# A change to a kernel

A Trainium2 kernel in Tile for eight cores. Each change is traced through the code before it is run; then its result is given, and at the end why.

## The kernel

This version passes the check below. Parts that the changes do not touch are left out, as marked.

~~~python
import ml_dtypes
import numpy as np
from contextlib import ExitStack
import concourse.bass as bass
from concourse import mybir
from concourse.libnrt import PhysicalAddress, get_dma_mask_from_physical, logical_to_physical_core_id
F32 = mybir.dt.float32
BF = mybir.dt.bfloat16
U32 = mybir.dt.uint32
AF = mybir.ActivationFunctionType
ALU = mybir.AluOpType
AX = mybir.AxisListType
PE = mybir.EngineType.PE
ACT = mybir.EngineType.Activation
SP = mybir.EngineType.SP
DVE = mybir.EngineType.DVE
POOL = mybir.EngineType.Pool
NEG = -1e30
def input_shard_spec():
    return {
        "x": (("core_a", "core_b"), None, None),
        "ctx_1024": (("core_a", "core_b"), None, None),
    }
def _const_ident():
    return np.eye(128, dtype=np.float32).astype(ml_dtypes.bfloat16)
def _const_bf():
    k = np.arange(128)[:, None]
    q = np.arange(128)[None, :]
    utri = (k <= q).astype(np.float32)
    ones = np.ones((128, 128), np.float32)
    iota = np.tile(np.arange(1, 129, dtype=np.float32)[None, :], (128, 1))
    iota8 = np.tile(np.arange(8, dtype=np.float32)[None, :], (128, 1))
    even = ((np.arange(128) // 16) % 2 == 0).astype(np.float32)[:, None]
    return np.concatenate([utri, ones, iota, iota8, even, 1.0 - even], axis=1).astype(ml_dtypes.bfloat16)
def _const_mask():
    m = np.zeros((2, 128, 4, 256), np.float32)
    p = np.arange(128)
    for h in range(2):
        for t in range(2):
            qpos = ((3 - t) if h else t) * 128 + p
            for kb in range(4):
                kpos = kb * 128 + p
                m[h, :, kb, t * 128:(t + 1) * 128] = np.where(kpos[:, None] > qpos[None, :], NEG, 0.0)
    return m.reshape(2, 128, 1024).astype(ml_dtypes.bfloat16)
def kernel(tc, ins, outs):
    nc = tc.nc
    out = outs[0]
    V, S, T, G, P = nc.vector, nc.scalar, nc.tensor, nc.gpsimd, nc.sync
    id_d = nc.inline_tensor(_const_ident(), name="cident")
    cb_d = nc.inline_tensor(_const_bf(), name="cbf")
    cm_d = nc.inline_tensor(_const_mask(), name="cmask")
    with ExitStack() as es:
        sb = es.enter_context(tc.sbuf_pool(name="sb", bufs=1))
        wk = es.enter_context(tc.sbuf_pool(name="wk", bufs=2))
        order = ExitStack()
        es.enter_context(order)
        order.enter_context(tc.manual_schedule(engines={PE, ACT, SP}))
        pools = ExitStack()
        cur = {}
        def phase(name, n_big, n_sm):
            pools.close()
            cur["p"] = pools.enter_context(tc.psum_pool(name=name, bufs=1, reuse_waits="tile"))
            cur["n"] = (n_big, n_sm)
        def sm(name, dt=F32):
            return cur["p"].tile([128, 512 if dt is F32 else 1024], dt, name=name, tag="sm", bufs=cur["n"][1])
        def big(name):
            return cur["p"].tile([128, 2, 512], F32, name=name, tag="big", bufs=cur["n"][0])
        phase("psA", 0, 8)
        x = ins["x"]
        ctx = ins["ctx_1024"]
        def wview(key):
            return ins[key].rearrange("(c p) n -> p c n", p=128)
        def wtile(nm):
            return sb.tile([128, 2, 256], BF, name=nm)
        zz = sb.tile([128, 512], BF, name="zz")
        V.memset(zz[:], 0.0)
        def warm(n, w=512):
            pz = sm("pz")
            for _ in range(n):
                T.matmul(pz[:, 0:w], lhsT=zz[:, 0:128], rhs=zz[:, 0:w], start=True, stop=True, skip_group_check=True)
        warm(8)
        xs = sb.tile([128, 4, 256], BF, name="xs")
        P.dma_start(out=xs[:], in_=x[0, :, :].rearrange("(t p) n -> p t n", p=128))
        ident = sb.tile([128, 128], BF, name="ident")
        S.dma_start(out=ident[:], in_=id_d[:, :])
        wk1, wq1, wv1, wo1 = wtile("wk1"), wtile("wq1"), wtile("wv1"), wtile("wo1")
        S.dma_start(out=wk1[:], in_=wview("L0_attn_Wk"))
        S.dma_start(out=wq1[:], in_=wview("L0_attn_Wq"))
        S.preload_act_table_set("natural_log_exp_and_others")
        brow1 = sb.tile([6, 128], BF, name="brow1")
        for i, key in enumerate(("L0_attn_bk", "L0_attn_bq", "L0_attn_bv")):
            G.dma_start(out=brow1[2 * i:2 * i + 2, :], in_=ins[key].rearrange("(a b) -> a b", b=128))
        h_t = T.partition_id() % 2
        h_g = G.partition_id() % 2
        mask = sb.tile([128, 4, 256], BF, name="mask")
        G.dma_start(out=mask[:], in_=cm_d[bass.ds(h_g, 1), :, :].rearrange("a p (k n) -> (a p) k n", k=4))
        P.dma_start(out=wv1[:], in_=wview("L0_attn_Wv"))
        P.dma_start(out=wo1[:], in_=wview("L0_attn_Wo"))
        cs = sb.tile([128, 4, 256], BF, name="cs")
        P.dma_start(out=cs[:], in_=ctx[0, :, :].rearrange("(t p) n -> p t n", p=128))
        cb = sb.tile([128, 394], BF, name="cb")
        P.dma_start(out=cb[:], in_=cb_d[:, :])
        utri = cb[:, 0:128]
        ones = cb[:, 128:256]
        iota = cb[:, 256:384]
        iota8 = cb[:, 384:392]
        xw = sb.tile([128, 4, 2, 256], BF, name="xw")
        for i, key in enumerate(("L0_xattn_Wk", "L0_xattn_Wv", "L0_xattn_Wq", "L0_xattn_Wo")):
            P.dma_start(out=xw[:, i], in_=wview(key))
        brow2 = sb.tile([76, 128], BF, name="brow2")
        r = 0
        brofs = {}
        for key, n in (("L0_xattn_bk", 2), ("L0_xattn_bq", 2), ("L0_ffn_bs1", 8)):
            G.dma_start(out=brow2[r:r + n, :], in_=ins[key].rearrange("(a b) -> a b", b=128))
            brofs[key] = r
            r += n
        G.dma_start(out=brow2[r:r + 64, :], in_=ins["L0_ffn_b1"].rearrange("e (a b) -> (e a) b", b=128))
        brofs["L0_ffn_b1"] = r
        nb2 = r + 64
        xo = sb.tile([128, 2, 256], BF, name="xo")
        for t in range(2):
            G.dma_start(out=xo[:, t, :], in_=x[0, bass.ds(h_g * ((3 - 2 * t) * 128) + t * 128, 128), :])
        bo_b = sb.tile([128, 256], BF, name="bo_b")
        G.dma_start(out=bo_b[:], in_=ins["L0_attn_bo"].rearrange("(a n) -> a n", a=1).to_broadcast([128, 256]))
        orow = sb.tile([1, 3 * 256 + 8], BF, name="orow")
        for i, key in enumerate(("L0_xattn_bv", "L0_xattn_bo", "L0_ffn_bs2")):
            G.dma_start(out=orow[:, i * 256:(i + 1) * 256], in_=ins[key].rearrange("(a b) -> a b", a=1))
        G.dma_start(out=orow[:, 768:776], in_=ins["L0_ffn_gate_b"].rearrange("(a b) -> a b", a=1))
        gw = sb.tile([128, 2, 8], BF, name="gw")
        P.dma_start(out=gw[:], in_=wview("L0_ffn_gate_w"))
        b2 = sb.tile([8, 256], BF, name="b2")
        P.dma_start(out=b2[:], in_=ins["L0_ffn_b2"][:, :])
        ws1 = sb.tile([128, 2, 1024], BF, name="ws1")
        ws2 = sb.tile([128, 8, 256], BF, name="ws2")
        w1 = []
        w2 = []
        def moe_weight_loads(after):
            V.tensor_copy(out=ws1[0:1, 0, 0:1], in_=after)
            P.dma_start(out=ws1[:], in_=wview("L0_ffn_ws1"))
            P.dma_start(out=ws2[:], in_=ins["L0_ffn_ws2"].rearrange("(m p) n -> p m n", p=128))
            for e2 in range(4):
                a = sb.tile([128, 2, 2, 1024], BF, name=f"w1_{e2}")
                P.dma_start(out=a[:], in_=ins["L0_ffn_w1"][2 * e2:2 * e2 + 2].rearrange("e (c p) n -> p e c n", p=128))
                b = sb.tile([128, 2, 8, 256], BF, name=f"w2_{e2}")
                P.dma_start(out=b[:], in_=ins["L0_ffn_w2"][2 * e2:2 * e2 + 2].rearrange("e (m p) n -> p e m n", p=128))
                w1.extend([a[:, 0], a[:, 1]])
                w2.extend([b[:, 0], b[:, 1]])
        eps = sb.tile([128, 1], F32, name="eps")
        V.memset(eps[:], 1e-5)
        recv = sb.tile([128, 2, 2, 4, 256], BF, name="recv")
        V.memset(recv[:], 0.0)
        VE = sb.tile([128, 4, 257], BF, name="VE")
        V.memset(VE[:, :, 256:257], 1.0)
        V2 = sb.tile([128, 3, 16, 17], BF, name="V2")
        V.memset(V2[:, :, :, 16:17], 1.0)
        eo = sb.tile([128, 2], F32, name="eo")
        V.tensor_copy(out=eo[:], in_=cb[:, 392:394])
        xob = sb.tile([128, 2, 256], F32, name="xob")
        G.tensor_tensor(out=xob[:], in0=xo[:], in1=bo_b[:].unsqueeze(1).to_broadcast([128, 2, 256]), op=ALU.add)
        xT = sb.tile([128, 2, 512], BF, name="xT")
        for c in range(2):
            pt = sm("pt_x", BF)
            for t in range(4):
                T.transpose(pt[:, t * 128:(t + 1) * 128], xs[:, t, c * 128:(c + 1) * 128], ident[:])
            (S.copy if c else V.tensor_copy)(out=xT[:, c, :], in_=pt[:, 0:512])
        bcol1 = sb.tile([128, 6], F32, name="bcol1")
        pt = sm("pt_b1", BF)
        T.transpose(pt[:, 0:6], brow1[:, :], ident[0:6, 0:6])
        V.tensor_copy(out=bcol1[:], in_=pt[:, 0:6])
        KT = sb.tile([128, 2, 512], BF, name="KT")
        QT = sb.tile([128, 2, 256], BF, name="QT")
        VT = sb.tile([128, 2, 512], BF, name="VT")
        def proj512(w, dst, b0):
            for m in range(2):
                pk = sm("pk")
                for c in range(2):
                    T.matmul(pk[:], lhsT=w[:, c, m * 128:(m + 1) * 128], rhs=xT[:, c, :], start=c == 0, stop=c == 1)
                if m == 0:
                    V.tensor_scalar(out=dst[:, 0, :], in0=pk[:], scalar1=bcol1[:, b0:b0 + 1], scalar2=None, op0=ALU.add)
                else:
                    S.activation(out=dst[:, 1, :], in_=pk[:], func=AF.Identity, bias=bcol1[:, b0 + 1:b0 + 2])
        def blk(t):
            return h_t * ((3 - 2 * t) * 128) + t * 128
        proj512(wk1, KT, 0)
        for m in range(2):
            pq = sm("pq")
            for t in range(2):
                for c in range(2):
                    T.matmul(pq[:, t * 128:(t + 1) * 128], lhsT=wq1[:, c, m * 128:(m + 1) * 128],
                             rhs=xT[:, c, bass.ds(blk(t), 128)], start=c == 0, stop=c == 1)
            if m == 0:
                V.tensor_scalar(out=QT[:, 0, :], in0=pq[:, 0:256], scalar1=bcol1[:, 2:3], scalar2=None, op0=ALU.add)
            else:
                S.activation(out=QT[:, 1, :], in_=pq[:, 0:256], func=AF.Identity, bias=bcol1[:, 3:4])
        PT = sb.tile([128, 4, 256], BF, name="PT")
        for kb in range(4):
            if kb % 2 == 0:
                sc = sm("sc")
            o = sc[:, (kb % 2) * 256:(kb % 2) * 256 + 256]
            for m in range(2):
                T.matmul(o, lhsT=KT[:, m, kb * 128:(kb + 1) * 128], rhs=QT[:, m, :], start=m == 0, stop=False)
            T.matmul(o, lhsT=ident[:], rhs=mask[:, kb, :], start=False, stop=True)
            if kb % 2:
                S.activation(out=PT[:, kb - 1:kb + 1, :].rearrange("p k n -> p (k n)"), in_=sc[:], func=AF.Exp,
                             scale=1.0 / 16)
        cT = sb.tile([128, 2, 384], BF, name="cT")
        xwT = sb.tile([128, 4, 2, 256], BF, name="xwT")
        K2f = sb.tile([128, 2, 384], BF, name="K2f")
        K2 = [sb.tile([128, 2, 384], BF, name=f"K2_{par}") for par in range(2)]
        bcol = sb.tile([128, nb2], F32, name="bcol")
        def bc(key, i):
            o = brofs[key] + i
            return bcol[:, o:o + 1]
        def xw_transpose(i, eng):
            pt = sm("pt_w", BF)
            for ec in range(2):
                for fc in range(2):
                    o = ec * 256 + fc * 128
                    T.transpose(pt[:, o:o + 128], xw[:, i, fc, ec * 128:(ec + 1) * 128], ident[:])
            (V.tensor_copy if eng is V else S.copy)(out=xwT[:, i].rearrange("p c n -> p (c n)"), in_=pt[:, 0:512])
        proj512(wv1, VT, 4)
        for c in range(2):
            pt = sm("pt_c", BF)
            for t in range(3):
                T.transpose(pt[:, t * 128:(t + 1) * 128],
                            cs[:].rearrange("p t n -> p (t n)")[:, bass.ds(2 * blk(t) + c * 128, 128)], ident[:])
            V.tensor_copy(out=cT[:, c, :], in_=pt[:, 0:384])
        xw_transpose(0, V)
        xw_transpose(1, S)
        for t in range(4):
            if t % 2 == 0:
# ... lines 232 to 235 left out
            if t % 2:
                (S.copy if t == 3 else V.tensor_copy)(out=VE[:, t - 1:t + 1, 0:256],
                                                      in_=pv[:].rearrange("p (t n) -> p t n", t=2))
        pt = sm("pt_b", BF)
        T.transpose(pt[:, 0:nb2], brow2[:, :], ident[0:nb2, 0:nb2])
        V.tensor_copy(out=bcol[:], in_=pt[:, 0:nb2])
        for m in range(2):
            pk = sm("pk2")
            for c in range(2):
                T.matmul(pk[:, 0:384], lhsT=xwT[:, 0, c, m * 128:(m + 1) * 128], rhs=cT[:, c, :], start=c == 0, stop=c == 1)
            S.activation(out=K2f[:, m, :], in_=pk[:, 0:384], func=AF.Identity, bias=bc("L0_xattn_bk", m))
            for par in range(2):
                V.tensor_scalar(out=K2[par][:, m, :], in0=K2f[:, m, :], scalar1=eo[:, par:par + 1], scalar2=None, op0=ALU.mult)
        def ln_stats(xin, pfx):
            st = wk.tile([128, 6], F32, name="st", tag=f"st{pfx}")
            V.bn_stats(out=st[:], in_=xin)
            mv = wk.tile([128, 2], F32, name="mv", tag=f"mv{pfx}")
            V.bn_aggr(out=mv[:], in_=st[:])
            ln = wk.tile([128, 1], F32, name="ln", tag=f"ln{pfx}")
            S.activation(out=ln[:], in_=mv[:, 1:2], func=AF.Ln, bias=eps[:])
            rs = wk.tile([128, 1], F32, name="rs", tag=f"rs{pfx}")
            S.activation(out=rs[:], in_=ln[:], func=AF.Exp, scale=-0.5)
            return mv, rs
        def ln_apply(eng, o, xin, mv, rs):
            eng.tensor_scalar(out=o, in0=xin, scalar1=mv[:, 0:1], scalar2=rs[:], op0=ALU.subtract, op1=ALU.mult)
        x1f = sb.tile([128, 2, 256], F32, name="x1f")
        x1l = sb.tile([128, 2, 256], BF, name="x1l")
        x1b = sb.tile([128, 2, 256], BF, name="x1b")
        rsum = sb.tile([128, 66], F32, name="rsum")
        def self_pv(q, probs, ri, eng):
            po = sm("po")
            for k in range(4):
                T.matmul(po[:, 0:257], lhsT=probs(k), rhs=VE[:, k, :], start=k == 0, stop=k == 3)
            V.reciprocal(out=ri, in_=po[:, 256:257])
            xp = wk.tile([128, 256], F32, name="xp")
            V.scalar_tensor_tensor(out=xp[:], in0=po[:, 0:256], scalar=ri, in1=xob[:, q, :], op0=ALU.mult, op1=ALU.add)
            mv, rs = ln_stats(xp[:], "a")
            ln_apply(V, x1b[:, q, :], xp[:], mv, rs)
            ln_apply(eng, x1f[:, q, :], xp[:], mv, rs)
            eng.tensor_tensor(out=x1l[:, q, :], in0=x1f[:, q, :], in1=x1b[:, q, :], op=ALU.subtract)
        xw_transpose(2, S)
        for t in range(3):
            if t % 2 == 0:
                pv = sm("pv3")
            o = pv[:, (t % 2) * 256:(t % 2) * 256 + 256]
            for c in range(2):
                T.matmul(o, lhsT=cT[:, c, t * 128:(t + 1) * 128], rhs=xwT[:, 1, c, :], start=c == 0, stop=False)
            T.matmul(o, lhsT=ones[0:1, :], rhs=orow[:, 0:256], start=False, stop=True)
            if t == 1:
                S.copy(out=V2[:, 0:2, :, 0:16], in_=pv[:].rearrange("p (t h d) -> p t h d", d=16, t=2))
        S.copy(out=V2[:, 2, :, 0:16], in_=pv[:, 0:256].rearrange("p (h d) -> p h d", d=16))
        for q in range(2):
            self_pv(q, lambda k: PT[:, k, q * 128:(q + 1) * 128], rsum[:, 64 + q:65 + q], G)
        xw_transpose(3, V)
        moe_weight_loads(bcol[0:1, 0:1])
        def transpose256(src, name, pool=sb):
            dst = pool.tile([128, 2, 256], BF, name=name)
            for t in range(2):
                pt = sm("pt_" + name, BF)
                for c in range(2):
                    T.transpose(pt[:, c * 128:(c + 1) * 128], src[:, t, c * 128:(c + 1) * 128], ident[:])
                V.tensor_copy(out=dst[:, :, t * 128:(t + 1) * 128], in_=pt[:, 0:256].rearrange("p (c n) -> p c n", c=2))
            return dst
        Q2 = sb.tile([128, 2, 256], BF, name="Q2")
        def project_q2(x1T):
            for m in range(2):
                pq = sm("pq2")
                for c in range(2):
                    T.matmul(pq[:, 0:256], lhsT=xwT[:, 2, c, m * 128:(m + 1) * 128], rhs=x1T[:, c, :], start=c == 0, stop=c == 1)
                if m == 0:
                    V.tensor_scalar(out=Q2[:, m, :], in0=pq[:, 0:256], scalar1=bc("L0_xattn_bq", m), scalar2=None, op0=ALU.add)
                else:
                    S.activation(out=Q2[:, m, :], in_=pq[:, 0:256], func=AF.Identity, bias=bc("L0_xattn_bq", m))
        project_q2(transpose256(x1b, "x1T"))
        phase("psB", 2, 2)
        units = []
        for c in range(2):
            units += [("own", c, par, gp) for par in range(2) for gp in range(2)] + [("nbr", c, 0, gp) for gp in range(2)]
        pps = {}
        AC = {}
        def scores(u):
            kind, c, par, gp = units[u]
            s2 = big("sc2")
            if kind == "own":
                for gi in range(2):
                    g = gp * 2 + gi
                    rows = slice(32 * g, 32 * g + 32)
                    for kb in range(2):
                        T.matmul(s2[:, gi, kb * 256:(kb + 1) * 256], lhsT=K2[par][rows, c, kb * 128:(kb + 1) * 128],
                                 rhs=Q2[rows, c, :], start=True, stop=True, tile_position=(32 * g, 0))
                pp = wk.tile([128, 2, 2, 256], BF, name="pp", tag="pp", bufs=4)
                S.activation(out=pp[:].rearrange("p a b n -> p a (b n)"), in_=s2[:], func=AF.Exp, scale=0.25)
            else:
                for gi in range(2):
                    g = gp * 2 + gi
                    rows = slice(32 * g, 32 * g + 32)
                    for pa in range(2):
                        T.matmul(s2[:, gi, pa * 128:(pa + 1) * 128], lhsT=K2[pa][rows, c, 256:384],
                                 rhs=Q2[rows, c, 128:256], start=True, stop=True, tile_position=(32 * g, 0))
                pp = wk.tile([128, 2, 2, 128], BF, name="pn", tag="pn", bufs=3)
                S.activation(out=pp[:].rearrange("p a b n -> p a (b n)"), in_=s2[:, :, 0:256], func=AF.Exp, scale=0.25)
            pps[u] = pp
        def pv_unit(u):
            kind, c, par, gp = units[u]
            pp = pps[u]
            if (c, 0) not in AC:
                for q in range(2):
                    AC[c, q] = [sm("AC")[:, 0:272].rearrange("p (a h d) -> p a h d", a=2, h=8), True]
            def mm(q, a, hh, lhsT, kb, last):
                t = AC[c, q]
                T.matmul(t[0][:, a, hh, :], lhsT=lhsT, rhs=V2[:, kb, c * 8 + hh, :], start=t[1], stop=last, skip_group_check=True)
                t[1] = False
            if kind == "own":
                for q in range(2):
                    for gi in range(2):
                        hh = (gp * 2 + gi) * 2 + par
                        for kb in range(2):
                            w = pp[:, gi, kb, q * 128:(q + 1) * 128]
                            if kb == q:
                                mm(q, 0, hh, w, kb, True)
                            mm(q, 1, hh, w, kb, kb == 1 and q == 0)
            else:
                for gi in range(2):
                    for pa in range(2):
                        mm(1, 1, (gp * 2 + gi) * 2 + pa, pp[:, gi, pa, :], 2, True)
        tO = sb.tile([128, 2, 2, 2, 128], BF, name="tO")
        def combine(c, q):
            t = AC[c, q][0]
            i = 16 * (2 * c + q)
            rr = rsum[:, i:i + 16].rearrange("p (a h) -> p a h", a=2)
            V.reciprocal(out=rr, in_=t[:, :, :, 16])
            V.tensor_tensor(out=tO[:, q, c].rearrange("p a (h d) -> p a h d", d=16), in0=t[:, :, :, 0:16],
                            in1=rr.unsqueeze(3).to_broadcast([128, 2, 8, 16]), op=ALU.mult)
        OT = sb.tile([128, 2, 2, 128], BF, name="OT")
        po2 = []
        def out_transpose(c, q, eng):
            pt = big("pt_o")[:, 0, :]
            for a in range(2):
                T.matmul(pt[:, 0:128], lhsT=tO[:, q, c, a, :], rhs=ident[:], start=a == 0, stop=a == 1)
            (S.copy if eng is S else V.tensor_copy)(out=OT[:, q, c, :], in_=pt[:, 0:128])
        def out_start():
            for q in range(2):
                po2.append(cur["p"].tile([128, 256], F32, name="po2", tag=f"po2_{q}", bufs=1))
                T.matmul(po2[q][:], lhsT=ident[:], rhs=x1b[:, q, :], start=True, stop=False)
                T.matmul(po2[q][:], lhsT=ident[:], rhs=x1l[:, q, :], start=False, stop=False)
                T.matmul(po2[q][:], lhsT=ones[0:1, :], rhs=orow[:, 256:512], start=False, stop=False)
        def out_proj(c, q):
            T.matmul(po2[q][:], lhsT=OT[:, q, c, :], rhs=xwT[:, 3, c, :], start=False, stop=c == 1)
        for u in range(2):
            scores(u)
        for u in range(len(units)):
            kind, c, par, gp = units[u]
            if u + 2 < len(units):
                scores(u + 2)
            pv_unit(u)
            if kind == "own" and (par, gp) == (1, 1):
                combine(c, 0)
            if kind == "nbr" and gp == 1:
                combine(c, 1)
            if u == 7:
                out_start()
        x2f = sb.tile([128, 2, 256], F32, name="x2f")
        x2l = sb.tile([128, 2, 256], BF, name="x2l")
        x2b = sb.tile([128, 2, 256], BF, name="x2b")
        for q in range(2):
            out_transpose(0, q, S)
        for q in range(2):
            out_proj(0, q)
        for q in range(2):
            out_transpose(1, q, S)
            out_proj(1, q)
        sts = []
        for q in range(2):
            mv, rs = ln_stats(po2[q][:], "b")
            ln_apply(V, x2b[:, q, :], po2[q][:], mv, rs)
            sts.append((mv, rs))
        S.preload_act_table_set("gelu_and_others")
        phase("psC", 0, 6)
        def gate(x2T_, pool, eng):
            pg = sm("pg")
            for t in range(2):
                o = pg[:, t * 8:(t + 1) * 8]
                for c in range(2):
                    T.matmul(o, lhsT=x2T_[:, c, t * 128:(t + 1) * 128], rhs=gw[:, c, :], start=c == 0, stop=False)
                T.matmul(o, lhsT=ones[0:1, :], rhs=orow[:, 768:776], start=False, stop=True)
            lg = pool.tile([128, 2, 8], F32, name="lg")
            V.tensor_copy(out=lg[:].rearrange("p t e -> p (t e)"), in_=pg[:, 0:16])
            mx = pool.tile([128, 2, 8], F32, name="mx")
            ix = pool.tile([128, 2, 8], U32, name="ix")
            for t in range(2):
                V.max(out=mx[:, t, :], in_=lg[:, t, :])
                V.max_index(out=ix[:, t, :], in_max=mx[:, t, :], in_values=lg[:, t, :])
            ixf = pool.tile([128, 2, 2], F32, name="ixf")
            V.tensor_copy(out=ixf[:], in_=ix[:, :, 0:2])
            oh = pool.tile([128, 2, 2, 8], F32, name="oh")
            for t in range(2):
                V.tensor_tensor(out=oh[:, t], in0=iota8.unsqueeze(1).to_broadcast([128, 2, 8]),
                                in1=ixf[:, t, :].unsqueeze(2).to_broadcast([128, 2, 8]), op=ALU.is_equal)
            Mb = pool.tile([128, 2, 8], BF, name="Mb")
            V.tensor_tensor(out=Mb[:], in0=oh[:, :, 0, :], in1=oh[:, :, 1, :], op=ALU.add)
            df = pool.tile([128, 2], F32, name="df")
            eng.tensor_tensor(out=df[:], in0=mx[:, :, 0], in1=mx[:, :, 1], op=ALU.subtract)
            th = pool.tile([128, 2], F32, name="th")
            S.activation(out=th[:], in_=df[:], func=AF.Tanh, scale=0.5)
            wt = pool.tile([128, 2, 2], F32, name="wt")
            eng.tensor_scalar(out=wt[:, :, 0], in0=th[:], scalar1=0.5, scalar2=0.5, op0=ALU.mult, op1=ALU.add)
            eng.tensor_scalar(out=wt[:, :, 1], in0=th[:], scalar1=-0.5, scalar2=0.5, op0=ALU.mult, op1=ALU.add)
            ohw = pool.tile([128, 2, 2, 8], F32, name="ohw")
            for t in range(2):
                eng.tensor_tensor(out=ohw[:, t], in0=oh[:, t], in1=wt[:, t, :].unsqueeze(2).to_broadcast([128, 2, 8]), op=ALU.mult)
            Cf = pool.tile([128, 2, 8], F32, name="Cf")
            eng.tensor_tensor(out=Cf[:], in0=ohw[:, :, 0, :], in1=ohw[:, :, 1, :], op=ALU.add)
            Cb = pool.tile([128, 2, 8], BF, name="Cb")
            eng.tensor_copy(out=Cb[:], in_=Cf[:])
            return Mb, Cf, Cb
        x2T = transpose256(x2b, "x2T")
        Mb, Cf, Cb = gate(x2T, sb, G)
        for q in range(2):
            ln_apply(V, x2f[:, q, :], po2[q][:], *sts[q])
            G.tensor_tensor(out=x2l[:, q, :], in0=x2f[:, q, :], in1=x2b[:, q, :], op=ALU.subtract)
        yac = cur["p"].tile([128, 512], F32, name="yac")
        ptb = cur["p"].tile([128, 512], F32, name="ptb")
        yacc = [yac[:, t * 256:(t + 1) * 256] for t in range(2)]
        hs = sb.tile([128, 8, 256], BF, name="hs")
        def shared1(half):
            for bk in range(2):
                ph = sm("phs")
                for mi in range(2):
                    m = 4 * half + 2 * bk + mi
                    for c in range(2):
                        T.matmul(ph[:, mi * 256:(mi + 1) * 256], lhsT=ws1[:, c, m * 128:(m + 1) * 128], rhs=x2T[:, c, :],
                                 start=c == 0, stop=c == 1)
                for mi in range(2):
                    m = 4 * half + 2 * bk + mi
                    S.activation(out=hs[:, m, :], in_=ph[:, mi * 256:(mi + 1) * 256], func=AF.Gelu,
                                 bias=bc("L0_ffn_bs1", m))
        shared1(0)
        shared1(1)
        pp_ = sm("ppos")
        T.matmul(pp_[:, 0:16], lhsT=utri, rhs=Mb[:].rearrange("p t e -> p (t e)"), start=True, stop=False)
        T.matmul(pp_[:, 8:16], lhsT=ones, rhs=Mb[:, 0, :], start=False, stop=True)
        rcl = sb.tile([128, 66], F32, name="rcl")
        G.tensor_scalar(out=rcl[:], in0=rsum[:], scalar1=1e-30, scalar2=1e20, op0=ALU.max, op1=ALU.min)
        rbad = sb.tile([128, 66], BF, name="rbad")
        V.tensor_tensor(out=rbad[:], in0=rcl[:], in1=rsum[:], op=ALU.not_equal)
        T.matmul(pp_[0:1, 32:98], lhsT=ones[:, 0:1], rhs=rbad[:], start=True, stop=True)
        for t in range(2):
            T.matmul(pp_[0:1, 128:136], lhsT=ones[:, 0:1], rhs=Mb[:, t, :], start=t == 0, stop=t == 1)
        vpos = sb.tile([128, 16], F32, name="vpos")
        V.tensor_tensor(out=vpos[:], in0=pp_[:, 0:16], in1=Mb[:].rearrange("p t e -> p (t e)"), op=ALU.mult)
        Pe = sb.tile([128, 8, 2, 128], BF, name="Pe")
        PeW = sb.tile([128, 8, 2, 128], BF, name="PeW")
        for e in range(8):
            for t in range(2):
                V.tensor_scalar(out=Pe[:, e, t, :], in0=iota, scalar1=vpos[:, t * 8 + e:t * 8 + e + 1], scalar2=None,
                                op0=ALU.is_equal)
                G.tensor_scalar(out=PeW[:, e, t, :], in0=iota, scalar1=vpos[:, t * 8 + e:t * 8 + e + 1],
                                scalar2=Cf[:, t, e:e + 1], op0=ALU.is_equal, op1=ALU.mult)
        flf = sb.tile([1, 16], F32, name="flf")
        V.memset(flf[:], 0.0)
        V.tensor_reduce(out=flf[:, 1:2], in_=pp_[0:1, 32:98], op=ALU.add, axis=AX.X)
        V.tensor_copy(out=flf[:, 2:10], in_=pp_[0:1, 128:136])
        V.tensor_reduce(out=flf[:, 0:1], in_=pp_[0:1, 128:136], op=ALU.max, axis=AX.X)
        V.tensor_scalar(out=flf[:, 0:1], in0=flf[:, 0:1], scalar1=128.0, scalar2=0.0, op0=ALU.subtract, op1=ALU.max)
        V.tensor_tensor(out=flf[:, 0:1], in0=flf[:, 0:1], in1=flf[:, 1:2], op=ALU.add)
        fl = sb.tile([1, 16], mybir.dt.int32, name="fl")
        V.tensor_copy(out=fl[:], in_=flf[:])
# ... lines 503 to 509 left out
        CT = sb.tile([8, 2, 128], BF, name="CT")
# ... lines 511 to 513 left out
        def dispatch(e, Pe=hot):
            pgx = sm("pgx")
            for c in range(2):
                for t in range(2):
                    T.matmul(pgx[:, c * 128:(c + 1) * 128], lhsT=x2b[:, t, c * 128:(c + 1) * 128], rhs=Pe[e, t],
                             start=t == 0, stop=t == 1)
            XT[e] = wk.tile([128, 2, 128], BF, name="XT", tag="XT", bufs=2)
            V.tensor_copy(out=XT[e][:].rearrange("p c n -> p (c n)"), in_=pgx[:, 0:256])
        def slots_t(e, PeW=hotw):
            o = ptb[:, (e % 2) * 256:(e % 2) * 256 + 256]
            for t in range(2):
                T.matmul(o[:, t * 128:(t + 1) * 128], lhsT=PeW[e, t], rhs=ident[:], start=True, stop=True)
            PTe[e] = wk.tile([128, 256], BF, name="PTe", tag="PTe", bufs=3)
            V.tensor_copy(out=PTe[e][:], in_=o)
        def first(e):
            hT[e] = wk.tile([128, 8, 128], BF, name="hT", tag="hT", bufs=2)
# ... lines 530 to 540 left out
        def second(e):
            py = sm("py")
            for m in range(8):
                T.matmul(py[:, 0:256], lhsT=hT[e][:, m, :], rhs=w2[e][:, m, :], start=m == 0, stop=m == 7)
            Y[e] = wk.tile([128, 256], BF, name="Y", tag="Y", bufs=2)
            V.tensor_copy(out=Y[e][:], in_=py[:, 0:256])
        def scatter(e):
            for t in range(2):
                T.matmul(yacc[t], lhsT=PTe[e][:, t * 128:(t + 1) * 128], rhs=Y[e][:], start=False, stop=e == 7,
                         skip_group_check=True)
# ... lines 551 to 574 left out
        def more_slots(e):
            vp2 = slow.tile([128, 2], F32, name="vp2")
# ... lines 577 to 579 left out
            pe2 = slow.tile([128, 1, 2, 128], BF, name="pe2")
            pw2 = slow.tile([128, 1, 2, 128], BF, name="pw2")
# ... lines 582 to 590 left out
        def safe_path():
            for q in range(2):
# ... lines 593 to 598 left out
                mxs = slow.tile([128, 1], F32, name="mxs")
                V.tensor_reduce(out=mxs[:], in_=s[:], op=ALU.max, axis=AX.X)
                nms = slow.tile([128, 1], F32, name="nms")
                V.tensor_scalar(out=nms[:], in0=mxs[:], scalar1=-1.0 / 16, scalar2=None, op0=ALU.mult)
                p = slow.tile([128, 512], BF, name="p_self")
# ... lines 604 to 607 left out
                pT = slow.tile([128, 4, 128], BF, name="pT_self")
                V.tensor_copy(out=pT[:].rearrange("p k n -> p (k n)"), in_=pt[:, 0:512])
                ri = slow.tile([128, 1], F32, name="ri_self")
                self_pv(q, lambda k: pT[:, k, :], ri[:], V)
            project_q2(transpose256(x1b, "x1T_s", slow))
            Os = slow.tile([128, 2, 256], BF, name="Os")
            for q in range(2):
                nk = 2 + q
                for hd in range(16):
# ... lines 617 to 623 left out
                    mx2 = slow.tile([128, 2], F32, name="mx2")
                    nm2 = slow.tile([128, 2], F32, name="nm2")
                    l2 = slow.tile([128, 2], F32, name="l2")
                    pr = [slow.tile([128, 128], F32, name="p_own"), slow.tile([128, 384], F32, name="p_win")]
# ... lines 628 to 638 left out
                    w = slow.tile([128, 384], BF, name="w_x")
# ... lines 640 to 643 left out
                    wT = slow.tile([128, 384], BF, name="wT_x")
# ... lines 645 to 651 left out
            acc = slow.tile([128, 2, 256], F32, name="acc")
# ... lines 653 to 664 left out
            hsl = slow.tile([128, 8, 256], BF, name="hsl")
            CTs = slow.tile([8, 2, 128], BF, name="CTs")
# ... lines 667 to 692 left out
        mine = [sb.tile([128, 256], BF, name=f"mine{t}") for t in range(2)]
        def final_norm():
            st = [wk.tile([128, 6], F32, name="st", tag="stc") for t in range(2)]
            mv = [wk.tile([128, 2], F32, name="mv", tag="mvc") for t in range(2)]
            ln = [wk.tile([128, 1], F32, name="ln", tag="lnc") for t in range(2)]
            rs = [wk.tile([128, 1], F32, name="rs", tag="rsc") for t in range(2)]
# ... lines 699 to 707 left out
        order.enter_context(tc.manual_schedule(engines={PE, ACT, SP, DVE}))
# ... lines 709 to 726 left out
                def phys(r):
                    return logical_to_physical_core_id(arm.logical - rank + r, arm.node_id_4, trn_type="TRN2")
# ... lines 729 to 744 left out
~~~

## The check

Each version is built for the chip and then run in the instruction-level simulator with its race detector on. The run must end, and the outputs must be finite and agree with the reference within bounds. A version can fail by a data race, a semaphore race, a deadlock, NaN or inf, wrong values, a read of memory that it has not written, or a refusal by the build. The simulator fills memory that was never written with NaN and refuses most reads of bytes that still belong to an earlier tile. Tile gives a tile its slot at its first write; tiles of one tag take their slots in the order in which the code first writes them, while other ready work may be reordered; a deadlock over slots is found when the kernel is built.

## Change 1, to the kernel above

~~~diff
--- before.py
+++ after.py
@@ -84,22 +84,25 @@
         ident = sb.tile([128, 128], BF, name="ident")
         S.dma_start(out=ident[:], in_=id_d[:, :])
         wk1, wq1, wv1, wo1 = wtile("wk1"), wtile("wq1"), wtile("wv1"), wtile("wo1")
+        S.dma_start(out=wq1[:], in_=wview("L0_attn_Wq"))
         S.dma_start(out=wk1[:], in_=wview("L0_attn_Wk"))
-        S.dma_start(out=wq1[:], in_=wview("L0_attn_Wq"))
         S.preload_act_table_set("natural_log_exp_and_others")
         brow1 = sb.tile([6, 128], BF, name="brow1")
-        for i, key in enumerate(("L0_attn_bk", "L0_attn_bq", "L0_attn_bv")):
-            G.dma_start(out=brow1[2 * i:2 * i + 2, :], in_=ins[key].rearrange("(a b) -> a b", b=128))
+        def brow_load(i):
+            key = ("L0_attn_bk", "L0_attn_bq", "L0_attn_bv")[i]
+            P.dma_start(out=brow1[2 * i:2 * i + 2, :], in_=ins[key].rearrange("(a b) -> a b", b=128))
+        brow_load(1)
+        brow_load(0)
         h_t = T.partition_id() % 2
         h_g = G.partition_id() % 2
         mask = sb.tile([128, 4, 256], BF, name="mask")
         G.dma_start(out=mask[:], in_=cm_d[bass.ds(h_g, 1), :, :].rearrange("a p (k n) -> (a p) k n", k=4))
         P.dma_start(out=wv1[:], in_=wview("L0_attn_Wv"))
+        brow_load(2)
         P.dma_start(out=wo1[:], in_=wview("L0_attn_Wo"))
         cs = sb.tile([128, 4, 256], BF, name="cs")
         P.dma_start(out=cs[:], in_=ctx[0, :, :].rearrange("(t p) n -> p t n", p=128))
         cb = sb.tile([128, 394], BF, name="cb")
-        P.dma_start(out=cb[:], in_=cb_d[:, :])
         utri = cb[:, 0:128]
         ones = cb[:, 128:256]
         iota = cb[:, 256:384]
@@ -107,6 +110,8 @@
         xw = sb.tile([128, 4, 2, 256], BF, name="xw")
         for i, key in enumerate(("L0_xattn_Wk", "L0_xattn_Wv", "L0_xattn_Wq", "L0_xattn_Wo")):
             P.dma_start(out=xw[:, i], in_=wview(key))
+            if i == 1:
+                P.dma_start(out=cb[:], in_=cb_d[:, :])
         brow2 = sb.tile([76, 128], BF, name="brow2")
         r = 0
         brofs = {}
@@ -181,7 +186,6 @@
                     S.activation(out=dst[:, 1, :], in_=pk[:], func=AF.Identity, bias=bcol1[:, b0 + 1:b0 + 2])
         def blk(t):
             return h_t * ((3 - 2 * t) * 128) + t * 128
-        proj512(wk1, KT, 0)
         for m in range(2):
             pq = sm("pq")
             for t in range(2):
@@ -192,6 +196,7 @@
                 V.tensor_scalar(out=QT[:, 0, :], in0=pq[:, 0:256], scalar1=bcol1[:, 2:3], scalar2=None, op0=ALU.add)
             else:
                 S.activation(out=QT[:, 1, :], in_=pq[:, 0:256], func=AF.Identity, bias=bcol1[:, 3:4])
+        proj512(wk1, KT, 0)
         PT = sb.tile([128, 4, 256], BF, name="PT")
         for kb in range(4):
             if kb % 2 == 0:
@@ -236,26 +241,21 @@
             if t % 2:
                 (S.copy if t == 3 else V.tensor_copy)(out=VE[:, t - 1:t + 1, 0:256],
                                                       in_=pv[:].rearrange("p (t n) -> p t n", t=2))
-        pt = sm("pt_b", BF)
-        T.transpose(pt[:, 0:nb2], brow2[:, :], ident[0:nb2, 0:nb2])
-        V.tensor_copy(out=bcol[:], in_=pt[:, 0:nb2])
-        for m in range(2):
-            pk = sm("pk2")
-            for c in range(2):
-                T.matmul(pk[:, 0:384], lhsT=xwT[:, 0, c, m * 128:(m + 1) * 128], rhs=cT[:, c, :], start=c == 0, stop=c == 1)
-            S.activation(out=K2f[:, m, :], in_=pk[:, 0:384], func=AF.Identity, bias=bc("L0_xattn_bk", m))
-            for par in range(2):
-                V.tensor_scalar(out=K2[par][:, m, :], in0=K2f[:, m, :], scalar1=eo[:, par:par + 1], scalar2=None, op0=ALU.mult)
-        def ln_stats(xin, pfx):
+        def ln_moments(xin, pfx):
             st = wk.tile([128, 6], F32, name="st", tag=f"st{pfx}")
             V.bn_stats(out=st[:], in_=xin)
             mv = wk.tile([128, 2], F32, name="mv", tag=f"mv{pfx}")
             V.bn_aggr(out=mv[:], in_=st[:])
+            return mv
+        def ln_rstd(mv, pfx):
             ln = wk.tile([128, 1], F32, name="ln", tag=f"ln{pfx}")
             S.activation(out=ln[:], in_=mv[:, 1:2], func=AF.Ln, bias=eps[:])
             rs = wk.tile([128, 1], F32, name="rs", tag=f"rs{pfx}")
             S.activation(out=rs[:], in_=ln[:], func=AF.Exp, scale=-0.5)
-            return mv, rs
+            return rs
+        def ln_stats(xin, pfx):
+            mv = ln_moments(xin, pfx)
+            return mv, ln_rstd(mv, pfx)
         def ln_apply(eng, o, xin, mv, rs):
             eng.tensor_scalar(out=o, in0=xin, scalar1=mv[:, 0:1], scalar2=rs[:], op0=ALU.subtract, op1=ALU.mult)
         x1f = sb.tile([128, 2, 256], F32, name="x1f")
@@ -273,7 +273,24 @@
             ln_apply(V, x1b[:, q, :], xp[:], mv, rs)
             ln_apply(eng, x1f[:, q, :], xp[:], mv, rs)
             eng.tensor_tensor(out=x1l[:, q, :], in0=x1f[:, q, :], in1=x1b[:, q, :], op=ALU.subtract)
+        pt = sm("pt_b", BF)
+        T.transpose(pt[:, 0:nb2], brow2[:, :], ident[0:nb2, 0:nb2])
+        V.tensor_copy(out=bcol[:], in_=pt[:, 0:nb2])
+        def k2_proj(m, eng):
+            pk = sm("pk2")
+            for c in range(2):
+                T.matmul(pk[:, 0:384], lhsT=xwT[:, 0, c, m * 128:(m + 1) * 128], rhs=cT[:, c, :], start=c == 0, stop=c == 1)
+            S.activation(out=K2f[:, m, :], in_=pk[:, 0:384], func=AF.Identity, bias=bc("L0_xattn_bk", m))
+            for par in range(2):
+                eng.tensor_scalar(out=K2[par][:, m, :], in0=K2f[:, m, :], scalar1=eo[:, par:par + 1], scalar2=None,
+                                  op0=ALU.mult)
+        k2_proj(0, V)
+        for q in range(2):
+            self_pv(q, lambda k: PT[:, k, q * 128:(q + 1) * 128], rsum[:, 64 + q:65 + q], G)
+        moe_weight_loads(bcol[0:1, 0:1])
         xw_transpose(2, S)
+        k2_proj(1, G)
+        xw_transpose(3, S)
         for t in range(3):
             if t % 2 == 0:
                 pv = sm("pv3")
@@ -284,17 +301,15 @@
             if t == 1:
                 S.copy(out=V2[:, 0:2, :, 0:16], in_=pv[:].rearrange("p (t h d) -> p t h d", d=16, t=2))
         S.copy(out=V2[:, 2, :, 0:16], in_=pv[:, 0:256].rearrange("p (h d) -> p h d", d=16))
-        for q in range(2):
-            self_pv(q, lambda k: PT[:, k, q * 128:(q + 1) * 128], rsum[:, 64 + q:65 + q], G)
-        xw_transpose(3, V)
-        moe_weight_loads(bcol[0:1, 0:1])
-        def transpose256(src, name, pool=sb):
+        def transpose256(src, name, pool=sb, fill=0):
             dst = pool.tile([128, 2, 256], BF, name=name)
             for t in range(2):
                 pt = sm("pt_" + name, BF)
                 for c in range(2):
                     T.transpose(pt[:, c * 128:(c + 1) * 128], src[:, t, c * 128:(c + 1) * 128], ident[:])
                 V.tensor_copy(out=dst[:, :, t * 128:(t + 1) * 128], in_=pt[:, 0:256].rearrange("p (c n) -> p c n", c=2))
+                if fill:
+                    warm(fill, 256)
             return dst
         Q2 = sb.tile([128, 2, 256], BF, name="Q2")
         def project_q2(x1T):
@@ -302,15 +317,13 @@
                 pq = sm("pq2")
                 for c in range(2):
                     T.matmul(pq[:, 0:256], lhsT=xwT[:, 2, c, m * 128:(m + 1) * 128], rhs=x1T[:, c, :], start=c == 0, stop=c == 1)
-                if m == 0:
-                    V.tensor_scalar(out=Q2[:, m, :], in0=pq[:, 0:256], scalar1=bc("L0_xattn_bq", m), scalar2=None, op0=ALU.add)
-                else:
-                    S.activation(out=Q2[:, m, :], in_=pq[:, 0:256], func=AF.Identity, bias=bc("L0_xattn_bq", m))
+                V.tensor_scalar(out=Q2[:, m, :], in0=pq[:, 0:256], scalar1=bc("L0_xattn_bq", m), scalar2=None, op0=ALU.add)
         project_q2(transpose256(x1b, "x1T"))
         phase("psB", 2, 2)
         units = []
         for c in range(2):
-            units += [("own", c, par, gp) for par in range(2) for gp in range(2)] + [("nbr", c, 0, gp) for gp in range(2)]
+            for par in range(2):
+                units += [("own", c, par, gp) for gp in range(2)] + [("nbr", c, 0, par)]
         pps = {}
         AC = {}
         def scores(u):
@@ -367,20 +380,24 @@
             V.tensor_tensor(out=tO[:, q, c].rearrange("p a (h d) -> p a h d", d=16), in0=t[:, :, :, 0:16],
                             in1=rr.unsqueeze(3).to_broadcast([128, 2, 8, 16]), op=ALU.mult)
         OT = sb.tile([128, 2, 2, 128], BF, name="OT")
-        po2 = []
+        po2 = [cur["p"].tile([128, 512], F32, name="po2", tag=f"po2_{q}", bufs=1) for q in range(2)]
         def out_transpose(c, q, eng):
-            pt = big("pt_o")[:, 0, :]
+            o = po2[q][:, 256 + c * 128:256 + (c + 1) * 128]
             for a in range(2):
-                T.matmul(pt[:, 0:128], lhsT=tO[:, q, c, a, :], rhs=ident[:], start=a == 0, stop=a == 1)
-            (S.copy if eng is S else V.tensor_copy)(out=OT[:, q, c, :], in_=pt[:, 0:128])
-        def out_start():
-            for q in range(2):
-                po2.append(cur["p"].tile([128, 256], F32, name="po2", tag=f"po2_{q}", bufs=1))
-                T.matmul(po2[q][:], lhsT=ident[:], rhs=x1b[:, q, :], start=True, stop=False)
-                T.matmul(po2[q][:], lhsT=ident[:], rhs=x1l[:, q, :], start=False, stop=False)
-                T.matmul(po2[q][:], lhsT=ones[0:1, :], rhs=orow[:, 256:512], start=False, stop=False)
+                T.matmul(o, lhsT=tO[:, q, c, a, :], rhs=ident[:], start=False, stop=a == 1, skip_group_check=True)
+            (S.copy if eng is S else V.tensor_copy)(out=OT[:, q, c, :], in_=o)
+        def out_mm(q, lhsT, rhs, start=False, stop=False):
+            T.matmul(po2[q][:, 0:256], lhsT=lhsT, rhs=rhs, start=start, stop=stop, skip_group_check=True)
         def out_proj(c, q):
-            T.matmul(po2[q][:], lhsT=OT[:, q, c, :], rhs=xwT[:, 3, c, :], start=False, stop=c == 1)
+            out_mm(q, OT[:, q, c, :], xwT[:, 3, c, :], stop=c == 1)
+        extra = {}
+        for q in range(2):
+            extra[2 + 3 * q] = lambda q=q: out_mm(q, ident[:], x1b[:, q, :], start=True)
+            extra[3 + 3 * q] = lambda q=q: out_mm(q, ident[:], x1l[:, q, :])
+            extra[4 + 3 * q] = lambda q=q: out_mm(q, ones[0:1, :], orow[:, 256:512])
+        extra[8] = lambda: [out_transpose(0, q, V) for q in range(2)]
+        extra[9] = lambda: out_proj(0, 0)
+        extra[10] = lambda: out_proj(0, 1)
         for u in range(2):
             scores(u)
         for u in range(len(units)):
@@ -392,23 +409,22 @@
                 combine(c, 0)
             if kind == "nbr" and gp == 1:
                 combine(c, 1)
-            if u == 7:
-                out_start()
+            if u in extra:
+                extra[u]()
         x2f = sb.tile([128, 2, 256], F32, name="x2f")
         x2l = sb.tile([128, 2, 256], BF, name="x2l")
         x2b = sb.tile([128, 2, 256], BF, name="x2b")
-        for q in range(2):
-            out_transpose(0, q, S)
-        for q in range(2):
-            out_proj(0, q)
+        order.close()
+        order.enter_context(tc.manual_schedule(engines={PE, ACT, SP, DVE}))
         for q in range(2):
             out_transpose(1, q, S)
+        for q in range(2):
             out_proj(1, q)
-        sts = []
+        warm(3)
+        sts = [ln_moments(po2[q][:, 0:256], "b") for q in range(2)]
+        sts = [(mv, ln_rstd(mv, "b")) for mv in sts]
         for q in range(2):
-            mv, rs = ln_stats(po2[q][:], "b")
-            ln_apply(V, x2b[:, q, :], po2[q][:], mv, rs)
-            sts.append((mv, rs))
+            ln_apply(V, x2b[:, q, :], po2[q][:, 0:256], *sts[q])
         S.preload_act_table_set("gelu_and_others")
         phase("psC", 0, 6)
         def gate(x2T_, pool, eng):
@@ -448,11 +464,13 @@
             Cb = pool.tile([128, 2, 8], BF, name="Cb")
             eng.tensor_copy(out=Cb[:], in_=Cf[:])
             return Mb, Cf, Cb
-        x2T = transpose256(x2b, "x2T")
+        x2T = transpose256(x2b, "x2T", fill=1)
         Mb, Cf, Cb = gate(x2T, sb, G)
         for q in range(2):
-            ln_apply(V, x2f[:, q, :], po2[q][:], *sts[q])
+            ln_apply(V, x2f[:, q, :], po2[q][:, 0:256], *sts[q])
             G.tensor_tensor(out=x2l[:, q, :], in0=x2f[:, q, :], in1=x2b[:, q, :], op=ALU.subtract)
+        order.close()
+        order.enter_context(tc.manual_schedule(engines={PE, ACT, SP}))
         yac = cur["p"].tile([128, 512], F32, name="yac")
         ptb = cur["p"].tile([128, 512], F32, name="ptb")
         yacc = [yac[:, t * 256:(t + 1) * 256] for t in range(2)]
~~~

### Trace

1. The hunks, in order.
- wq1 is loaded before wk1 on the ACT queue. The brow1 rows move from G to SP, in order 1, 0, 2. cb's load moves after xw index 1.
- proj512(wk1, KT, 0) moves below the QT loop (psA "sm" tiles, KT, QT).
- ln_stats splits into ln_moments and ln_rstd (tags st/mv/ln/rs).
- pt_b and the K2 work become k2_proj(m, eng), with m=1 on G. self_pv, moe_weight_loads and the xw transposes are reordered. Index 3 goes to S.
- transpose256 gains fill. project_q2 runs on V only.
- The units interleave own, own, nbr for each par.
- po2 becomes two [128,512] tiles, with out_transpose writing columns 256:512. out_start becomes the table extra, u=2..10.
- DVE joins the manual order from out_transpose(1) to x2l. warm(3) is added in psB, and warm(1,256) twice in psC.

2. Are all brow1 rows written before bcol1's transpose? Rows 2:4, 0:2 and 4:6 are written by brow_load(1), (0) and (2), all before `T.transpose(pt[:, 0:6], brow1[:, :], ...)`. Tile tracks each DMA as a producer. Moving them to SP could matter if they cast, because the Trainium skill's DMA page permits a cast only from GpSimd. The SP queue already loads x, the W tensors and the bias `ins["L0_ffn_b2"]` into BF tiles, so a bf16 source is the consistent reading for the other biases. Their dtype is not printed, which leaves a small doubt.

3. cb: the slices utri, ones, iota and iota8 are now taken before the DMA. Slicing is symbolic, as with `yacc = [yac[...]]`, which precedes any write of yac. The first reader is `V.tensor_copy(out=eo[:], in_=cb[:, 392:394])`, after the xw loop. The order closes.

4. QT before KT: QT reads wq1, xT and bcol1[:, 2:4], and KT reads wk1 and bcol1[:, 0:2]. psA has 8 "sm" slots, and each old tile that is read is drained by V or S copies that depend only on earlier PE work. No cycle.

5. k2_proj: bcol is written from pt_b just before k2_proj(0, V). For m=1, G runs `tensor_scalar` with K2f and eo, both SBUF. The PSUM read stays on S, so GpSimd touches no PSUM. xwT[0] and cT are ready above. K2[:, 1] is first read by units with c=1 (u=6, issued in trip u=4), long after. Closed.

6. self_pv moves earlier. It reads PT, VE (columns 0:256 copied above, column 256 from memset) and xob. All are written above. On ACT in printed order: K2f[0]; Ln, Exp for q=0; Ln, Exp for q=1; then the copies, with K2f[1] between those of xwT[2] and xwT[3]. Ln waits on V's bn_aggr, which waits on PE's po. That PE work precedes xw_transpose(2), so nothing behind it on ACT is needed. moe_weight_loads takes bcol[0:1,0:1], already written. xwT[2] and xwT[3] are filled before project_q2 and out_proj. V2's copies precede phase psB.

7. Units for c=0 are u0 own(0,0), u1 own(0,1), u2 nbr gp0, u3 own(1,0), u4 own(1,1), u5 nbr gp1; c=1 repeats at 6..11. combine(0,0) is at u4 and combine(0,1) at u5. For q=0, all own units end at u4. For q=1, the last is u5. Tile AC(1,*) is first written at u6, with two "sm" slots held by AC(0,*). Their combines are traced at u4 and u5, so the slots come free.

8. Does nbr before own par=1 damage the sums? In AC(0,1) the only start=True is u0's first matmul, which clears the bank's bits. At u2, nbr gp0 writes hh 0..3, a=1: hh 0 and 2 have bits set by u0 and add; hh 1 and 3 have clear bits and overwrite. At u3, own par=1 gp0 adds hh 1 and 3 with start=False. The sum is the same. At u5, nbr gp1 adds hh 4..7 after u1 and u4.

9. Those hh 1 and 3 columns now end with stop False after an earlier stop True. Could the read in combine be wrong? The skill's PSUM page states that last_mm behaves like flag 0, and a synchronised read of a partial sum is allowed. Every mm carries `skip_group_check=True`. It closes on the data. How strict the check is about open groups is outside the printed text.

10. po2 banks. psB takes big 2×2 banks, sm 2, po2 1+1, which is 8. A [128,512] F32 tile is exactly 2 KiB, one bank, as before. No growth in banks.

11. The shared bank. q=0: u2 start=True on columns 0:256, u3 and u4 add. q=1: u5, u6, u7. At u8, out_transpose(0,q) writes 256:384 with start=False. The start at u2 or u5 cleared the bits over the whole bank, so a=0 overwrites and a=1 adds. No later start=True touches that bank, so the open sum in 0:256 survives. For c=1, columns 384:512 are also clear. tO for c=0 is complete at u4 and u5, before u8. The first-write order is right for both q.

12. V and S read columns of a bank that PE also writes. Is that a collision? Tile tracks same-bank pairs within a tensor and serializes them. OT(0,0) waits on the transpose matmuls, and out_proj(0,0) at u9 waits on OT(0,0). PE's wait at u9 is on V work traced before, whose inputs are older PE results. No cycle.

13. warm(3) takes an "sm" slot of psB: tiles AC(0,0), AC(0,1), AC(1,0), AC(1,1), pz. pz takes the slot freed by combine(1,0), u10, on V before the manual section. No reader is needed.

14. DVE manual order: moments q0, q1; x2b q0, q1; two x2T copies; gate's lg, max, index, ixf, oh, Mb; x2f q0, q1. ACT supplies ln and rs for both after both moments. mv and rs have bufs 2 and exactly two live tiles. G's df and wt and S's th feed no V op in that list. No backward wait.

15. Can psC create one? x2f reads po2 after psC opens. If po2's banks went to psC's first "sm" tiles, PE's transpose would wait on x2f, which DVE holds behind the x2T copies: a deadlock. po2's tile() calls now come before big and sm. The slot, however, is given at first write: big at scores(0), AC at u0, po2 only at u2 and u5, the same order as before, so po2 stays behind big and sm. psC's sm takes 6 banks first, with yac and ptb after them. Before x2f, psC uses pt, pz, pt, pz, pg: five of six slots, so no recycling either.

16. Other callers: transpose256(x1b, "x1T_s", slow) keeps its positional form with fill=0. ln_stats keeps its return pair. The printed part of safe_path calls self_pv and project_q2 with unchanged signatures; the rest of it is left out. order.close() followed by enter_context uses an ExitStack legally, and DVE is dropped again before yac.

17. No fault follows from the printed lines. The riskiest new access is out_transpose's start=False write into po2's second half, closed by `extra[2 + 3 * q]` with start=True running earlier. Next is x2f's late po2 read under in-order DVE, closed by first-write slot assignment. If something fails, a slot deadlock is likeliest. The forecast is a pass.

Verdict before the run: it passes the check (chance of passing: 77 in 100).

### Result

The version deadlocked.

~~~text
concourse.bass_interp.DeadlockException: Deadlock detected!
Core 0, ins I-672, BassTilePoolBoundary (release boundary of pool psB) from kernel.py::61 deadlocked waiting for instruction I-725, InstTensorScalarPtr from kernel.py::260 to complete in instruction I-672
Core 0, ins I-672, BassTilePoolBoundary (release boundary of pool psB) from kernel.py::61 deadlocked waiting for instruction I-727, InstTensorScalarPtr from kernel.py::260 to complete in instruction I-672
Core 0, ins I-672, BassTilePoolBoundary (release boundary of pool psB) from kernel.py::61 deadlocked waiting for instruction I-4698, BassTileRelease from test.py::541 to start in instruction I-672
Core 0, ins I-672, BassTilePoolBoundary (release boundary of pool psB) from kernel.py::61 deadlocked waiting for instruction I-4699, BassTileRelease from test.py::541 to start in instruction I-672
Core 0, ins I-673, BassTilePoolBoundary (alloc boundary of pool psC) from kernel.py::62 deadlocked waiting for instruction I-672, BassTilePoolBoundary (release boundary of pool psB) from kernel.py::61 to start in instruction I-673
Core 0, ins I-678, InstMatmult from kernel.py::309 deadlocked waiting for instruction I-673, BassTilePoolBoundary (alloc boundary of pool psC) from kernel.py::62 to complete in instruction I-678
Core 0, ins I-679, InstMatmult from kernel.py::309 deadlocked waiting for instruction I-673, BassTilePoolBoundary (alloc boundary of pool psC) from kernel.py::62 to complete in instruction I-679
Core 0, ins I-679, InstMatmult from kernel.py::309 deadlocked waiting for instruction I-678, InstMatmult from kernel.py::309 to start in instruction I-679
Core 0, ins I-680, InstTensorCopy from kernel.py::310 de
~~~

## Trying a fix

The release boundary of psB (I-672) waits for I-725 and I-727, two `ln_apply` instructions, and psC's alloc boundary (I-673) waits for I-672. psC's transposes I-678 and I-679 wait for I-673, and the x2T copy I-680 is stuck as well; there the message is cut. Only the two `x2f` calls read `po2` after `phase("psC", 0, 6)`. Adding DVE to the manual order set the fault off: it pins these calls behind the copies, which need the transposes. Step 15 counted slots but missed the wait of one pool for the whole of the previous one. Both `x2f` calls must precede the x2T copies on DVE. Placing them after `x2b`, ahead of the phase, keeps DVE ordered. No other printed read crosses a phase.

~~~diff
--- before.py
+++ after.py
@@ -426,4 +426,6 @@
         for q in range(2):
             ln_apply(V, x2b[:, q, :], po2[q][:, 0:256], *sts[q])
+        for q in range(2):
+            ln_apply(V, x2f[:, q, :], po2[q][:, 0:256], *sts[q])
         S.preload_act_table_set("gelu_and_others")
         phase("psC", 0, 6)
@@ -468,5 +470,4 @@
         Mb, Cf, Cb = gate(x2T, sb, G)
         for q in range(2):
-            ln_apply(V, x2f[:, q, :], po2[q][:, 0:256], *sts[q])
             G.tensor_tensor(out=x2l[:, q, :], in0=x2f[:, q, :], in1=x2b[:, q, :], op=ALU.subtract)
         order.close()
~~~

The last psB readers now need only `po2`, `mv` and `rs`, all produced before psC, so the release boundary can complete and the transposes can start. The number of instructions, the tiles and the slot counts stay as they were, and `x2l` on G still follows its inputs. The remaining risk is a second fault that the deadlock hid, in the shared `po2` banks or in left-out lines; the traced bits and slots make that less likely than a pass. Chance of passing: 86 in 100.

The patched version passed the check.

The pass bears out that, with the pool change where it stands and DVE in the manual order, the two x2f calls could not stay behind the x2T copies. The "must" above holds only with the pool change in that place. The patched version was not run on a chip. The patch cures the fault and adds no new wait beyond program order on DVE. It gives up having those copies and the gate's V work ahead of x2f. Moving `phase("psC", 0, 6)` below the last x2f call is another place, and would put x2T's and the gate's tiles in psB.

## Why change 1 failed

The rule that decides the case comes from the message: a new pool on the bytes of the old one opens only when the old one is released, and that release waits for the old pool's last readers. Here it covers the whole of psB, whichever of its banks psC's tiles take.

The kernel before change 1 had the pool change, the x2T copies and the x2f applies in the same order. DVE was not in its manual order there, so x2f could run ahead of the copies.

On a chip. The build stops while the instructions are being ordered, so no program exists and nothing reaches a chip.

The trace in hindsight. Step 15 had the right question and closed it wrongly. It argued from banks: "po2 stays behind big and sm", psC's sm "takes 6 banks first", so the slots under po2 would not be needed before x2f. The code shows a cue against that: `phase` calls `pools.close()` on all of psB before `tc.psum_pool` opens psC. The trace never examined `reuse_waits="tile"`.

Step 14's "No backward wait" listed x2f last on DVE, behind the x2T copies, but omitted the pool change that makes those copies depend on x2f. Step 17's "No fault follows from the printed lines" and its "closed by first-write slot assignment" rest on step 15 and fall with it, although it ranked x2f's late read among the risks and held a slot deadlock the likeliest failure, which was the right place to look. Step 13 accepted `warm(3)` on a psB slot, and the patched version passes with that call unchanged.

To carry over. When a change puts another engine under manual order, list that engine's reads of the old PSUM pool traced after the next pool opens, and check whether anything ahead of them on that engine needs the new pool, directly or through another engine's work.
